# A change to a kernel

A Trainium2 kernel in raw Bass. Each change is traced through the code before it is run; then its result is given, and at the end why.

## The inputs

From the reference program:

~~~python
kernel_name = 'mk_recurrent_d1_jaxref_r4_e15d0d'
_drawn_inputs = setup_inputs
def setup_inputs(seed: int=0):
    np.random.seed(seed)
    _w = jnp.asarray
    def _L0_attn_setup():
        import jax, jax.numpy as jnp
        import numpy as np
        import math
        N_EMBD = 256
        N_HEAD = 16
        HEAD_DIM = N_EMBD // N_HEAD
        BLOCK_SIZE = 512
        ROPE_BASE = 10000.0
        B, T = (4, 512)
        def _rope_cache(n_pos):
            theta = 1.0 / ROPE_BASE ** (jnp.arange(0, HEAD_DIM, 2, dtype=jnp.float32) / HEAD_DIM)
            idx_theta = jnp.arange(n_pos, dtype=jnp.float32)[:, None] * theta[None, :]
            return (jnp.cos(idx_theta), jnp.sin(idx_theta))
        def _apply_rope(x):
            cos, sin = _rope_cache(x.shape[1])
            cos = cos[None, :, None, :]
            sin = sin[None, :, None, :]
            xs = x.reshape(*x.shape[:-1], HEAD_DIM // 2, 2)
            x0, x1 = (xs[..., 0], xs[..., 1])
            out = jnp.stack([x0 * cos - x1 * sin, x1 * cos + x0 * sin], axis=-1)
            return out.reshape(x.shape)
        key = jax.random.key(seed)
        ks = jax.random.split(key, 5)
        x = jax.random.normal(ks[0], (B, T, N_EMBD), dtype=jnp.float32)
        s1 = 1.0 / math.sqrt(N_EMBD)
        W_attn = jax.random.uniform(ks[1], (N_EMBD, 3 * N_EMBD), jnp.float32, -s1, s1)
        b_attn = jax.random.uniform(ks[2], (3 * N_EMBD,), jnp.float32, -s1, s1)
        W_proj = jax.random.uniform(ks[3], (N_EMBD, N_EMBD), jnp.float32, -s1, s1)
        b_proj = jax.random.uniform(ks[4], (N_EMBD,), jnp.float32, -s1, s1)
        return {'x': x, 'W_attn': W_attn, 'b_attn': b_attn, 'W_proj': W_proj, 'b_proj': b_proj}
    _L0_attn_in = _L0_attn_setup()
    def _L0_ffn_setup():
        import jax, jax.numpy as jnp
        import numpy as np
        DIM = 256
        HIDDEN = 768
        SCALE = 1.0 / 127.0
        def _dequant(w_int, dtype):
            return w_int.astype(dtype) * jnp.asarray(SCALE, dtype)
        key = jax.random.key(seed)
        k_x, k_g, k_u, k_d = jax.random.split(key, 4)
        x = jax.random.normal(k_x, (4, 512, DIM), dtype=jnp.float32)
        w_gate = jax.random.randint(k_g, (HIDDEN, DIM), -127, 128, dtype=jnp.int32)
        w_up = jax.random.randint(k_u, (HIDDEN, DIM), -127, 128, dtype=jnp.int32)
        w_down = jax.random.randint(k_d, (DIM, HIDDEN), -127, 128, dtype=jnp.int32)
        return {'x': x, 'w_gate': w_gate, 'w_up': w_up, 'w_down': w_down}
    _L0_ffn_in = _L0_ffn_setup()
    _d = {'L0_attn_x': _L0_attn_in['x'], 'L0_attn_W_attn': _L0_attn_in['W_attn'], 'L0_attn_b_attn': _L0_attn_in['b_attn'], 'L0_attn_W_proj': _L0_attn_in['W_proj'], 'L0_attn_b_proj': _L0_attn_in['b_proj'], 'L0_ffn_w_gate': _L0_ffn_in['w_gate'], 'L0_ffn_w_up': _L0_ffn_in['w_up'], 'L0_ffn_w_down': _L0_ffn_in['w_down']}
    _x0 = _d['L0_attn_x']
    _d['L0_attn_x'] = jax.random.normal(jax.random.fold_in(jax.random.key(seed), 1), (8, 1024, 256), dtype=_x0.dtype)
    del _x0
    return _d
def setup_inputs(seed=0):
    import zlib
    import numpy as np
    out = dict(_drawn_inputs(seed))
    spreads = {}
    factors = {}
    for name, (base, spread) in spreads.items():
        noise = np.random.default_rng([zlib.crc32(name.encode()), seed]).standard_normal(out[name].shape)
        drawn = base * np.exp(spread * noise) if base else spread * noise
        out[name] = jnp.asarray(drawn.astype(out[name].dtype))
    for name, factor in factors.items():
        out[name] = (out[name] * factor).astype(out[name].dtype)
    return out
~~~

## The kernel

This version passes the check below. Parts that the changes do not touch are left out, as marked.

~~~python
import numpy as np
import concourse.bass as bass
from concourse import mybir
from contextlib import ExitStack
B, T, C, H, D, HID = 8, 1024, 256, 16, 16, 768
P = 128
TT = T // P
GROUPS, GH = 4, 4
STEPS = 12
CH = 512
PARTS = 3
MROW = PARTS * D
# ... lines 13 to 20 stand in the diff
QSCALE = 1.0 / 127.0
OUT_UNIT = 16.0
# ... lines 23 to 43 left out
TASKS = {
    0: [("FT", 1), ("DN", 1, 2)],
    1: [("DN", 1, 3)],
    2: [("FT", 0), ("XC", 0)],
    3: [("FP", 0)],
    4: [("UPG", 0, 0), ("UPG", 0, 1)],
# ... lines 50 to 90 left out
    47: [("DN", 1, 1)],
}
# ... lines 93 to 117 stand in the diff
PART_OF = {"HI": "UPU", "LO": "UPU", "FP_G": "FP", "FP_X": "FP"}
def parts_at(engine, kind, slot, half):
    found = []
    for name, late in sorted(LAG[engine].items(), key=lambda item: -item[1]):
        at = 2 * slot + half - late
        if at >= 0 and at % 2 == 0:
            found += [(name,) + t[1:] for t in tasks_at(kind, at // 2) if t[0] == PART_OF.get(name, name)]
    return found
# ... lines 126 to 132 stand in the diff
ORDER = {"pro": PRO, "epi": EPI}
for _kind in ("first", "mid", "last"):
    ORDER[_kind] = [t for slot in range(SLOTS)
                    for t in ([("MX", slot, 0)] if has_max(_kind, slot) else []) + tasks_at(_kind, slot)
                    + ([("MX", slot, 1)] if has_max(_kind, slot) else [])]
# ... lines 138 to 145 left out
        self.base = {"pro": 0, "first": n["pro"], "mid": n["pro"] + n["first"]}
# ... lines 147 to 149 left out
    def at(self, kind, i, event):
        k = self.base[kind] + self.seen[kind].index(event) + 1
        return k + (i - 1) * self.each if kind == "mid" else k
def names_of(kind, t):
    if t[0] == "MX":
        s = max_of(kind, 0, t[1])[2]
        return (0, 1) if t[2] == 0 or s in FULL else ()
# ... lines 157 to 175 stand in the diff
BY = {name: Tally(lambda k, t, name=name: [t] if t[0] in name.split("+") else [])
# ... lines 177 to 181 left out
    before = {"first": None, "mid": ("mid", i - 1), "last": ("mid", B - 2), "epi": ("last", B - 1)}[kind]
    return before and before + (BY["UPG+DN"].seen[before[0]][k],)
def th_buffer(kind, task):
# ... lines 185 to 190 stand in the diff
        return kind, i, ("MT", (g - 1) % GROUPS)
# ... lines 192 to 196 left out
def wait(eng, sem, count):
    if isinstance(count, int) and count <= 0:
        return
    eng.wait_ge(sem, count)
def stand(eng, sem):
    eng.sem_inc(sem, 1)
def build_program(nc, x, w_attn, b_attn, w_proj, b_proj, w_gate_t, w_up_t, w_down_t, rope_cos, rope_sin, out):
# ... lines 204 to 210 stand in the diff
    with ExitStack() as ctx:
        def sb(name, shape, dt):
            return ctx.enter_context(nc.sbuf_tensor(name, shape, dt))
        def sem(name):
            return ctx.enter_context(nc.semaphore(name))
        w16 = sb("w16", [P, 2, 2, 3 * C], fp16)
        w_pr = sb("w_pr", [P, 2, C], fp32)
# ... lines 218 to 222 left out
        b_vc = sb("b_vc", [P, 2], fp32)
        b_pr = sb("b_pr", [P, C], fp32)
        ident = sb("ident", [P, P], fp32)
# ... lines 226 to 229 left out
        xn = sb("xn", [P, TT, C], fp32)
# ... lines 231 to 234 left out
        q_st = sb("q_st", [P, GROUPS, 2, T], fp16)
        k_st = sb("k_st", [P, GROUPS, 2, T], fp16)
        v_pad = sb("v_pad", [P, TT, H, D + 1], fp32)
        pexp = sb("pexp", [P, NSET * GH, CH], fp32)
# ... lines 239 to 248 left out
        ga = sb("ga", [P, 2, CH], fp32)
        ups = sb("ups", [P, 2, CH], fp32)
        hf = sb("hf", [P, 2, CH], fp32)
        g2 = sb("g2", [P, TT, C], fp32)
        cosb = g2[:, 0, :].rearrange("p (a n) -> p a n", a=2)
        sinb = g2[:, 1, :].rearrange("p (a n) -> p a n", a=2)
# ... lines 255 to 263 stand in the diff
        ln6 = sb("ln6", [P, TT, 6], fp32)
        lnv = sb("lnv", [P, TT, 2], fp32)
        lne = sb("lne", [P, TT], fp32)
# ... lines 267 to 273 stand in the diff
        x_in = sem("x_in")
        w_in = {n: sem("w_in_" + n) for n in ("attn", "rope", "bias", "proj", "gate", "up", "down", "bias_v", "rest",
                                              "bias_all")}
        w_ready = sem("w_ready")
        w_high = sem("w_high")
        w_low = sem("w_low")
        w_chain = sem("w_chain")
        b_chain = sem("b_chain")
        b_turned = sem("b_turned")
        b_back = sem("b_back")
        bv_ready = sem("bv_ready")
        bp_chain = sem("bp_chain")
        const_ready = sem("const_ready")
        ones_ready = sem("ones_ready")
        ln_chain = sem("ln_chain")
        xn_ready = sem("xn_ready")
# ... lines 290 to 292 left out
        ring_free = [sem(f"ring_free{b}") for b in range(NRING)]
# ... lines 294 to 301 stand in the diff
        mrow_in = [sem(f"mrow_in{g}") for g in range(GROUPS)]
        st_ready = sem("st_ready")
# ... lines 304 to 313 left out
        so_biased = sem("so_biased")
        so_scaled = sem("so_scaled")
# ... lines 316 to 328 stand in the diff
            eng.tensor_scalar(xn[:, tt, :], xn[:, tt, :], lnv[:, tt, 0:1], rstd[:, tt:tt + 1],
                              ALU.subtract, ALU.mult).then_inc(xn_ready, 1)
        def rstd_steps(eng, kind, i, pause):
            base = LN_EACH * ln_number(kind, i) + 2 * TT
            def step(ins, k):
                ins.then_inc(ln_chain, 1)
                if k < 2 + 4 * NEWTON:
                    eng.wait_ge(ln_chain, base + k)
                    if pause is not None:
                        stand(eng, pause)
            eng.wait_ge(ln_chain, base)
            if pause is not None:
                stand(eng, pause)
            step(eng.tensor_scalar(lne[:, :], lnv[:, :, 1], EPS, None, ALU.add), 1)
            step(eng.tensor_scalar(rstd[:, :].bitcast(i32), lne[:, :].bitcast(i32), -0.5, float(0x5F3759DF),
                                   ALU.mult, ALU.add), 2)
            for it in range(NEWTON):
                k = 2 + 4 * it
                step(eng.tensor_tensor(lnt[:, :], rstd[:, :], rstd[:, :], ALU.mult), k + 1)
                step(eng.tensor_tensor(lnt[:, :], lnt[:, :], lne[:, :], ALU.mult), k + 2)
                step(eng.tensor_scalar(lnt[:, :], lnt[:, :], -0.5, 1.5, ALU.mult, ALU.add), k + 3)
                step(eng.tensor_tensor(rstd[:, :], rstd[:, :], lnt[:, :], ALU.mult), k + 4)
        def bank(kind, task, name=""):
            return BANK[kind, task, name]
        def use(kind, i, task, name=""):
            return USES[bank(kind, task, name)].at(kind, i, (task, name))
        def wait_ready(eng, kind, i, task, name=""):
# ... lines 356 to 365 stand in the diff
        w_raw = {
# ... lines 367 to 372 left out
        def _(sp):
            def store_parts(kind, i, hf_, which):
                for c in range(2):
                    wait_done(sp, kind, i, ("QK", hf_, which, c))
                    stand(sp, sp_stand)
# ... lines 378 to 393 stand in the diff
                return tiles[bass.ds(i, 1)].rearrange("b p t c -> p (b t) c")
            def load_x(i):
                sp.dma_start(xn[:, :, :], batch(x_tiles, i)).then_inc(x_in, 16)
            def store_maxima(kind, i, g):
                wait_done(sp, kind, i, ("MT", g))
                for jj in range(GH):
                    row = SIDE * (jj // 2) + MROW
                    sp.dma_start(q_st[row:row + 2, g, jj % 2, :], mT[2 * jj:2 * jj + 2, :]).then_inc(mrow_in[g], 16)
            def load_xo(i, tp):
                buf = tp % 2
# ... lines 404 to 414 stand in the diff
                    _, hf_, which, c = t
                    if t == [u for u in BY["QK"].seen[kind] if u[1:3] == (hf_, which)][-1]:
                        store_parts(kind, i, hf_, which)
                        if hf_ == 0 and which == 1:
                            for g in range(2):
                                load_stacks(i + 1, g, 2 * i + 3)
# ... lines 421 to 442 stand in the diff
                sp.dma_start(b_qk[:, :], bias_dram.rearrange("o (t p) -> p (o t)", p=P),
                             allow_slow_non_contiguous=True).then_inc(b_back, 16)
                store_parts("pro", 0, 0, 0)
# ... lines 446 to 462 stand in the diff
                for slot in range(SLOTS):
                    for half in range(2):
                        if half == 0 and slot == 0:
# ... lines 466 to 470 left out
                            if kind != "first":
                                load_xo(i - 1, 0)
# ... lines 473 to 483 stand in the diff
                    sp.wait_ge(o_out[buf], 16 * (2 * B + 1))
            run(sp, body, prologue, epilogue)
        @block.tensor
        def _(pe):
# ... lines 488 to 503 left out
            def maxima(kind, i, slot, half):
                _, g, s = max_of(kind, i, slot)
                t_ring = ("MX", slot, half)
                if half == 0:
# ... lines 508 to 514 stand in the diff
                for k, p in enumerate(heads):
# ... lines 516 to 551 left out
            def task(kind, i, t):
# ... lines 553 to 583 left out
                if t[0] in ("UPG", "UPU"):
# ... lines 585 to 589 left out
                    high, low = (xh1, xl1) if c else (xh, xl)
# ... lines 591 to 597 stand in the diff
                    products(dst[:, 0:C], [(hT[:, low, m, tt * P:(tt + 1) * P], w_dn[:, m, :])
                                           for m in range(HID // P) for low in range(2)]).then_inc(ready, 1)
                if t[0] == "YT":
# ... lines 601 to 604 left out
                    for tt in range(4):
                        mm = nc.tensor.transpose(dst[:, tt * P:(tt + 1) * P], yT[:, qc, tt * P:(tt + 1) * P],
# ... lines 607 to 615 stand in the diff
                    for kt in range(2):
                        for t2 in range(2):
                            mm = nc.tensor.transpose(dst[:, kt * 2 * P + t2 * P:kt * 2 * P + (t2 + 1) * P],
# ... lines 619 to 626 stand in the diff
                            mm = nc.tensor.matmul(dst[:, t2 * C:(t2 + 1) * C],
# ... lines 628 to 637 left out
                if t[0] == "BP":
# ... lines 639 to 641 left out
                    for kt in range(2):
                        mm = nc.tensor.matmul(dst[:, 0:C], bv_wide[:, kt, :], w_pr[:, kt, :], start=kt == 0, stop=kt == 1)
# ... lines 644 to 653 stand in the diff
                    if t[0] == "MT":
# ... lines 655 to 662 stand in the diff
                for slot in range(SLOTS):
# ... lines 664 to 681 left out
        def _(act):
# ... lines 683 to 698 left out
            def task(kind, i, t):
# ... lines 700 to 742 left out
                if t[0] == "MT":
                    if kind != "pro":
                        act.wait_ge(mrow_in[(t[1] - 1) % GROUPS], 16 * GH * (i + 1))
# ... lines 746 to 758 stand in the diff
                    g, n = divmod(slot, STEPS)
# ... lines 760 to 766 left out
                            task(kind, i, t)
# ... lines 768 to 774 stand in the diff
            def max_take(kind, i, slot, half):
# ... lines 776 to 816 left out
            def task(kind, i, t):
# ... lines 818 to 835 left out
                if t[0] == "UPG":
                    dve.wait_ge(th_ready, BY["UPG+DN"].at(kind, i, t))
                    wait(dve, h_full, BY["UPG"].at(kind, i, t) - 2)
# ... lines 839 to 845 stand in the diff
                    nc.vector.scalar_tensor_tensor(out=g2[:, 4 * c + tt, :], in0=th[:, th_buffer(kind, t), 0:C],
# ... lines 847 to 867 left out
            def weight_maxima():
                dve.wait_ge(w_in["attn"], 16)
                nc.vector.tensor_reduce(w_top[:, :], w_qkv.rearrange("p k (a n) -> p a k n", a=3), AX.XY,
                                        ALU.max, apply_absolute_value=True).then_inc(scale_chain, 1)
            def scales():
                def step(ins, count):
# ... lines 874 to 895 stand in the diff
                        nc.vector.tensor_scalar(table[:, which, :], table[:, which, :], unit[:, which:which + 1],
                                                None, ALU.mult).then_inc(scale_chain, 1)
# ... lines 898 to 928 stand in the diff
                        if has_max(kind, slot) and names_of(kind, ("MX", slot, half)):
                            max_take(kind, i, slot, half)
                        if half == 0 and slot + 1 < SLOTS:
                            for t in tasks_at(kind, slot + 1):
                                if t[0] == "MT":
# ... lines 934 to 942 stand in the diff
            def mask(i, g, n):
                pool.wait_ge(exp_done, GH * (STEPS * (4 * i + g) + n + 1))
# ... lines 945 to 948 left out
            def task(kind, i, t):
# ... lines 950 to 972 left out
                if t[0] == "LO":
                    _, c, m = t
                    pool.wait_ge(h_high, BY["UPU"].at(kind, i, ("UPU", c, m)))
                    nc.gpsimd.tensor_tensor(hT[:, 1, m, :], hf[:, m % 2, :], hT[:, 0, m, :], ALU.subtract)\
# ... lines 977 to 986 stand in the diff
                    if t[0] == "FP_G":
                        if tp == 3:
                            wait_done(pool, kind, i, ("DN", 1, 3))
                        pool.wait_ge(so_biased, k)
                        nc.gpsimd.tensor_tensor(s, s, g2[:, 2 * tp:2 * tp + 2, :].rearrange("p t c -> p (t c)"),
# ... lines 992 to 1001 stand in the diff
                pool.memset(tri[:, :, :], 0.0).then_inc(const0, 1)
                pool.wait_ge(const0, 4)
                for m in (ident, ident16, identb):
                    pool.affine_select(out=m[:, :], in_=m[:, :], compare_op=ALU.not_equal, fill=1.0, base=0,
                                       pattern=[[-1, P]], channel_multiplier=1).then_inc(const_ready, 1)
                pool.affine_select(out=tri[:, :, :], in_=tri[:, :, :], compare_op=ALU.is_ge, fill=NEG,
# ... lines 1008 to 1025 stand in the diff
                for name, w in (("gate", w_ga), ("up", w_up), ("down", w_dn)):
                    pool.wait_ge(w_in[name], 16)
# ... lines 1028 to 1030 left out
            def body(kind, i):
                for slot in range(SLOTS):
                    for half in range(2):
# ... lines 1034 to 1037 left out
                                mask(i if slot else i - 1, g, n)
                        for t in parts_at("gpsimd", kind, slot, half):
# ... lines 1040 to 1047 stand in the diff
    import concourse.bacc as _bacc
    from concourse import mybir as _mybir
# ... lines 1050 to 1077 left out
~~~

## The check

Each version is built for the chip and then run in the instruction-level simulator with its race detector on. The run must end, and the outputs must be finite and agree with the reference within bounds. A version can fail by a data race, a semaphore race, a deadlock, NaN or inf, wrong values, a read of memory that it has not written, or a refusal by the build. The simulator fills memory that was never written with NaN and refuses most reads of bytes that still belong to an earlier tile.

## Change 1, to the kernel above

~~~diff
--- before.py
+++ after.py
@@ -13,8 +13,7 @@
 SIDE = 64
 LEAD = 16
 NST, NRING, NSET = 3, 4, 3
-Q_PART = (0, 0, 1)
-K_PART = (0, 1, 0)
+STACK_LOADS = 12
 QK_BITS = 5
 QK_SCALE = 4.0 ** QK_BITS
 M_UNIT = 32768.0
@@ -93,25 +92,41 @@
 SLOTS = GROUPS * STEPS
 PRO_LN = [("LNS", p) for p in range(4)] + [("LNR",)] + [("LNA", tt) for tt in range(TT)]
 PRO_IN = ([("TX", 0, 0), ("TX", 1, 0), ("TX", 0, 1), ("TX", 1, 1)]
-          + [("QK", 0, 0, 0), ("QK", 0, 0, 1), ("QK", 0, 1, 0), ("QK", 0, 1, 1), ("V", 0, 0)])
+          + [("QK", 0, 0, 0), ("QK", 0, 0, 1), ("QK", 0, 1, 0), ("QK", 0, 1, 1), ("V", 0, 0), ("BP",)]
+          + [("QK", 1, 0, 0), ("QK", 1, 0, 1), ("QK", 1, 1, 0), ("QK", 1, 1, 1)])
 PRO_MX = [t for a in range(STEPS + 1) for t in (("MX", a, 0), ("MX", a, 1))] + [("MT", 0)] \
     + [t for a in range(STEPS + 1, LEAD) for t in (("MX", a, 0), ("MX", a, 1))]
-PRO_END = [("QK", 1, 0, 0), ("QK", 1, 0, 1), ("QK", 1, 1, 0), ("QK", 1, 1, 1), ("BP",)]
-PRO = PRO_LN + PRO_IN + PRO_MX + PRO_END
-EPI = [("DN", 1, 2), ("DN", 1, 3), ("YT", 3, 1), ("FT", 0), ("FT", 1), ("FP", 0), ("FP", 1),
-       ("FT", 2), ("FT", 3), ("FP", 2), ("FP", 3)]
+PRO = PRO_LN + PRO_IN + PRO_MX
+EPI = [("YT", 3, 1), ("FT", 2), ("FT", 3), ("FP", 2), ("FP", 3)]
+END_TASKS = {
+    29: [("UPG", 1, 0)],
+    30: [("DN", 0, 3)],
+    31: [("UPU", 1, 0)],
+    32: [("UPG", 1, 1)],
+    33: [("MT", 3), ("UPG", 1, 2), ("UPU", 1, 1)],
+    34: [("UPU", 1, 2)],
+    35: [("UPG", 1, 3), ("UPU", 1, 3)],
+    36: [("YT", 1, 1), ("UPG", 1, 4), ("UPU", 1, 4)],
+    37: [("YT", 2, 0), ("UPG", 1, 5), ("UPU", 1, 5)],
+    41: [("YT", 2, 1), ("DN", 1, 0)],
+    42: [("YT", 3, 0), ("DN", 1, 1)],
+    43: [("FT", 0, "end"), ("FT", 1, "end"), ("DN", 1, 2, "end")],
+    44: [("FP", 0, "end")],
+    45: [("DN", 1, 3, "end"), ("FP", 1, "end")],
+}
 def of_next(task):
     return task[0] in ("LNS", "LNR", "LNA", "TX", "QK") or task in (("V", 0, 0), ("MT", 0))
 def of_last(task):
-    return task[0] in ("FT", "FP") or task in (("DN", 1, 2), ("DN", 1, 3), ("YT", 3, 1))
+    return task[-1] != "end" and (task[0] in ("FT", "FP") or task in (("DN", 1, 2), ("DN", 1, 3), ("YT", 3, 1)))
 def tasks_at(kind, slot):
-    return [t for t in TASKS.get(slot, [])
+    tasks = END_TASKS if kind == "last" and slot >= min(END_TASKS) else TASKS
+    return [t for t in tasks.get(slot, [])
             if not (kind == "first" and of_last(t)) and not (kind == "last" and of_next(t))]
 def has_max(kind, slot):
     return kind != "last" or slot + LEAD < SLOTS
 LAG = {
     "scalar": {"TX": 0, "QK": 0, "UPG": 0, "UPU": 0, "V": 0, "DN": 0, "FT": 0, "FP": 0, "MT": 0, "HI": 3},
-    "vector": {"TX": 0, "QK": 0, "UPG": 0, "DN": 0, "YT": 0, "LNS": 1},
+    "vector": {"TX": 0, "QK": 0, "UPG": 0, "DN": 0, "YT": 0, "LNS": 1, "BP": 0},
     "gpsimd": {"LNR": 0, "LNA": 1, "XC": 1, "UPU": 2, "LO": 4, "FP": 2, "FP_G": 3, "FP_X": 4},
     "sync": {"QK": 2, "MT": 1, "FP": 5},
 }
@@ -126,7 +141,7 @@
 def parts_of(engine, tasks):
     return [(name,) + t[1:] for t in tasks for name in LAG[engine] if t[0] == PART_OF.get(name, name)]
 for _lags in LAG.values():
-    for _slot, _tasks in TASKS.items():
+    for _slot, _tasks in list(TASKS.items()) + list(END_TASKS.items()):
         for _t in _tasks:
             for _name, _late in _lags.items():
                 assert _t[0] != PART_OF.get(_name, _name) or 2 * _slot + _late < 2 * SLOTS, _t
@@ -157,19 +172,17 @@
     return () if t[0] in ("LNS", "LNR", "LNA", "XC") else ("",)
 def bank_uses():
     of = {}
-    for kind in ("pro", "mid", "epi"):
+    for kind in ORDER:
         n = 0
         for t in ORDER[kind]:
             for name in names_of(kind, t):
                 of[kind, t, name] = n % NRING
                 n += 1
-    for kind in ("first", "last"):
-        of.update({(kind, t, name): b for (k, t, name), b in of.items() if k == "mid" and t in ORDER[kind]})
     return of
 BANK = bank_uses()
 HID_SCALE = 0.25 * OUT_UNIT * QSCALE ** 3
 NEWTON = 3
-SCALE_STEPS = 16
+SCALE_STEPS = 17
 LN_EACH = 2 * TT + 2 + 4 * NEWTON
 USES = [Tally(lambda k, t, b=b: [(t, name) for name in names_of(k, t) if BANK[k, t, name] == b])
         for b in range(NRING)]
@@ -185,6 +198,8 @@
     return BY["UPG+DN"].seen[kind].index(task) % 2
 def in_body_before(kind, i):
     return {"first": ("pro", 0), "mid": ("mid", i - 1), "last": ("mid", B - 2)}[kind]
+def own_batch(i, task):
+    return i if task[-1] == "end" else i - 1
 def mt_before(kind, i, task):
     g = task[1]
     if g != 1:
@@ -204,7 +219,6 @@
     fp32, bf16, fp16, i32 = mybir.dt.float32, mybir.dt.bfloat16, mybir.dt.float16, mybir.dt.int32
     ALU, ACT, AX = mybir.AluOpType, mybir.ActivationFunctionType, mybir.AxisListType
     parts_dram = nc.dram_tensor("parts_scratch", (2, 2, 2, P, T), fp16).ap()
-    wmax_dram = nc.dram_tensor("weight_maxima_scratch", (P, 3), fp32).ap()
     bias_dram = nc.dram_tensor("bias_scratch", (1, 2 * C), fp32).ap()
     x_tiles = x.rearrange("b (t p) c -> b p t c", p=P)
     out_tiles = out.rearrange("b (t p) c -> b p t c", p=P)
@@ -255,9 +269,12 @@
         xo = sb("xo", [P, 2, 2, C], fp32)
         so = sb("so", [P, 2, 2 * C], fp32)
         b_all = so[:, 0, :].rearrange("p (a n) -> p a n", a=2)
-        w_all = so[:, 1, 0:3 * P]
         w_top = sb("w_top", [P, 3], fp32)
-        b_top = sb("b_top", [P, 2], fp32)
+        b_top = sb("b_top", [P, 3], fp32)
+        top3 = sb("top3", [3, 1], fp32)
+        diag3 = sb("diag3", [3, 3], fp32)
+        ones3 = sb("ones3", [3, P], fp32)
+        nb = sb("nb", [P, TT], fp32)
         top = sb("top", [P, 3], fp32)
         expo = sb("expo", [P, 5], i32)
         unit = sb("unit", [P, 3], fp32)
@@ -267,7 +284,7 @@
         lnt = sb("lnt", [P, TT], fp32)
         rstd = sb("rstd", [P, TT], fp32)
         w_qkv = pexp[:, 2 * GH:2 * GH + 3, :].rearrange("p a n -> p (a n)").rearrange("p (k n) -> p k n", k=2)
-        bv_wide = hf[:, 0, 0:2 * P].rearrange("p (k n) -> p k n", k=2)
+        bv_wide = ga[:, 0, 0:2 * P].rearrange("p (k n) -> p k n", k=2)
         st = ctx.enter_context(nc.psum_tensor("st", [P, NST, CH], fp32))
         ring = ctx.enter_context(nc.psum_tensor("ring", [P, NRING, CH], fp32))
         acc = ctx.enter_context(nc.psum_tensor("acc", [P, CH], fp32))
@@ -294,8 +311,10 @@
         qk_high = sem("qk_high")
         k_const = sem("k_const")
         scale_chain = sem("scale_chain")
-        wmax_out = sem("wmax_out")
-        wmax_in = sem("wmax_in")
+        wmax_turned = sem("wmax_turned")
+        b_zero = sem("b_zero")
+        nb_chain = sem("nb_chain")
+        nb_ready = sem("nb_ready")
         parts_out = [sem("q_parts_out"), sem("k_parts_out")]
         stack_in = [sem(f"stack_in{g}") for g in range(GROUPS)]
         mp_chain = sem("mp_chain")
@@ -316,13 +335,14 @@
         xo_in = [sem(f"xo_in{b}") for b in range(2)]
         o_ready = sem("o_ready")
         o_out = [sem(f"o_out{b}") for b in range(2)]
-        dve_stand, pool_stand, sp_stand = sem("dve_stand"), sem("pool_stand"), sem("sp_stand")
+        dve_stand, pool_stand = sem("dve_stand"), sem("pool_stand")
+        sp_stand, act_stand = sem("sp_stand"), sem("act_stand")
         block = ctx.enter_context(nc.Block())
-        def turn(eng, we, wo, cos, sin, tmp, chain):
+        def turn(eng, we, wo, cos, sin, tmp, chain, base=0):
             for dst, a, b in ((tmp[0], we, cos), (tmp[1], wo, sin), (tmp[2], wo, cos), (tmp[3], we, sin)):
                 last = eng.tensor_tensor(dst, a, b, ALU.mult)
             last.then_inc(chain, 1)
-            eng.wait_ge(chain, 1)
+            eng.wait_ge(chain, base + 1)
             eng.tensor_tensor(we, tmp[0], tmp[1], ALU.subtract)
             return eng.tensor_tensor(wo, tmp[2], tmp[3], ALU.add)
         def normalise(eng, tt):
@@ -356,10 +376,21 @@
             eng.wait_ge(ring_ready[bank(kind, task, name)], use(kind, i, task, name))
         def wait_done(eng, kind, i, task, name=""):
             eng.wait_ge(ring_free[bank(kind, task, name)], use(kind, i, task, name))
+        def load_stack(eng, pause, i, g, which, stores):
+            stack = (q_st, k_st)[which]
+            eng.wait_ge(parts_out[which], 16 * stores)
+            stand(eng, pause)
+            wait(eng, st_ready, STEPS * GH * (4 * i + g - GROUPS + 1))
+            rows = parts_dram[g // 2, which, :, 64 * (g % 2):64 * (g % 2) + 64, :]
+            parted = rows.rearrange("s (p a d) n -> a s d p n", a=2, d=D)
+            for a in range(2):
+                for r, part in enumerate((0, 0, 1) if which == 0 else (0, 1, 0)):
+                    eng.dma_start(stack[SIDE * a + D * r:SIDE * a + D * r + D, g, :, :], parted[a, part])\
+                        .then_inc(stack_in[g], 16)
         def run(engine, body, prologue, epilogue):
             prologue()
             body("first", 0)
-            with engine.Fori(1, B - 1) as i:
+            for i in range(1, B - 1):
                 body("mid", i)
             body("last", B - 1)
             epilogue()
@@ -378,16 +409,8 @@
                 sp.dma_start(parts_dram[hf_, which].rearrange("a p n -> p a n"),
                              parts[:, which, :, :]).then_inc(parts_out[which], 16)
             def load_stacks(i, g, stores):
-                for which, stack, part_of in ((0, q_st, Q_PART), (1, k_st, K_PART)):
-                    sp.wait_ge(parts_out[which], 16 * stores)
-                    stand(sp, sp_stand)
-                    wait(sp, st_ready, STEPS * GH * (4 * i + g - GROUPS + 1))
-                    for s in range(PARTS):
-                        src = parts_dram[g // 2, which, part_of[s], 64 * (g % 2):64 * (g % 2) + 64, :]
-                        sides = src.rearrange("(p a d) n -> a d p n", a=2, d=D)
-                        for a in range(2):
-                            sp.dma_start(stack[SIDE * a + D * s:SIDE * a + D * s + D, g, :, :], sides[a])\
-                                .then_inc(stack_in[g], 16)
+                for which in range(2):
+                    load_stack(sp, sp_stand, i, g, which, stores)
             def batch(tiles, i):
                 if isinstance(i, int):
                     return tiles[i]
@@ -404,11 +427,12 @@
                 sp.wait_ge(o_out[buf], 16 * (2 * i + tp // 2 + 1))
                 stand(sp, sp_stand)
                 sp.dma_start(xo[:, buf, :, :], batch(x_tiles, i)[:, 2 * tp:2 * tp + 2, :]).then_inc(xo_in[buf], 16)
-            def store_out(kind, i, tp):
+            def store_out(kind, i, t):
+                tp = t[1]
                 buf = tp % 2
-                sp.wait_ge(o_ready, 2 + BY["FP"].at(kind, i, ("FP", tp)))
+                sp.wait_ge(o_ready, 2 + BY["FP"].at(kind, i, t))
                 stand(sp, sp_stand)
-                sp.dma_start(batch(out_tiles, i - 1)[:, 2 * tp:2 * tp + 2, :], xo[:, buf, :, :])\
+                sp.dma_start(batch(out_tiles, own_batch(i, t))[:, 2 * tp:2 * tp + 2, :], xo[:, buf, :, :])\
                     .then_inc(o_out[buf], 16)
             def task(kind, i, t):
                 if t[0] == "QK":
@@ -421,22 +445,21 @@
                 if t[0] == "MT":
                     store_maxima(kind, i, t[1])
                 if t[0] == "FP":
-                    store_out(kind, i, t[1])
+                    store_out(kind, i, t)
                     if t[1] < 2:
-                        load_xo(i - 1, t[1] + 2)
+                        load_xo(own_batch(i, t), t[1] + 2)
             def prologue():
+                sp.dma_start(w_qkv, w_attn.rearrange("(k p) n -> p k n", p=P)).then_inc(w_in["attn"], 16)
                 load_x(0)
-                sp.dma_start(w_qkv, w_attn.rearrange("(k p) n -> p k n", p=P)).then_inc(w_in["attn"], 16)
+                sp.dma_start(b_all, b_attn[:, 0:2 * C].rearrange("o (a n) -> o a n", a=2).broadcast_to([P, 2, C]))\
+                    .then_inc(w_in["bias_all"], 16)
                 sp.dma_start(b_row[:, :], b_attn[:, 0:2 * C]).then_inc(w_in["bias"], 16)
                 sp.dma_start(cosb, rope_cos.rearrange("p (a n) -> p a n", a=2)).then_inc(w_in["rope"], 16)
                 sp.dma_start(sinb, rope_sin.rearrange("p (a n) -> p a n", a=2)).then_inc(w_in["rope"], 16)
-                sp.dma_start(b_all, b_attn[:, 0:2 * C].rearrange("o (a n) -> o a n", a=2).broadcast_to([P, 2, C]))\
-                    .then_inc(w_in["bias_all"], 16)
-                sp.wait_ge(scale_chain, 1)
-                sp.dma_start(wmax_dram, w_top[:, :]).then_inc(wmax_out, 16)
-                sp.wait_ge(wmax_out, 16)
-                sp.dma_start(w_all, wmax_dram.rearrange("(o q) a -> o (q a)", o=1).broadcast_to([P, 3 * P]))\
-                    .then_inc(wmax_in, 16)
+                sp.dma_start(b_vc[:, :], b_attn[:, 2 * C:3 * C].rearrange("o (k p) -> p (o k)", p=P),
+                             allow_slow_non_contiguous=True).then_inc(w_in["bias_v"], 16)
+                sp.dma_start(b_pr[:, :], b_proj.broadcast_to([P, C])).then_inc(w_in["rest"], 16)
+                sp.dma_start(w_pr[:, :, :], w_proj.rearrange("(k p) n -> p k n", p=P)).then_inc(w_in["proj"], 16)
                 sp.wait_ge(b_turned, 1)
                 sp.dma_start(bias_dram, b_row[:, :]).then_inc(b_back, 16)
                 sp.wait_ge(b_back, 16)
@@ -446,17 +469,13 @@
                 store_parts("pro", 0, 0, 1)
                 sp.wait_ge(k_const, 1)
                 for g in range(2):
-                    load_stacks(0, g, 1)
-                sp.dma_start(b_vc[:, :], b_attn[:, 2 * C:3 * C].rearrange("o (k p) -> p (o k)", p=P),
-                             allow_slow_non_contiguous=True).then_inc(w_in["bias_v"], 16)
-                sp.dma_start(b_pr[:, :], b_proj.broadcast_to([P, C])).then_inc(w_in["rest"], 16)
-                sp.dma_start(w_pr[:, :, :], w_proj.rearrange("(k p) n -> p k n", p=P)).then_inc(w_in["proj"], 16)
+                    load_stack(sp, sp_stand, 0, g, 0, 1)
                 sp.dma_start(w_raw["gate"], w_gate_t.rearrange("(k p) n -> p k n", p=P)).then_inc(w_in["gate"], 16)
                 sp.dma_start(w_raw["up"], w_up_t.rearrange("(k p) n -> p k n", p=P)).then_inc(w_in["up"], 16)
                 sp.dma_start(w_raw["down"], w_down_t.rearrange("(k p) n -> p k n", p=P)).then_inc(w_in["down"], 16)
-                store_maxima("pro", 0, 0)
                 store_parts("pro", 0, 1, 0)
                 store_parts("pro", 0, 1, 1)
+                store_maxima("pro", 0, 0)
                 for buf in range(2):
                     sp.sem_inc(o_out[buf], 16)
             def body(kind, i):
@@ -473,11 +492,12 @@
                                 load_xo(i - 1, 1)
                         if half == 0 and slot == 3:
                             load_stacks(i, 3, 2 * i + 2)
+                        if kind == "last" and half == 1 and slot == 32:
+                            load_xo(i, 0)
+                            load_xo(i, 1)
                         for t in parts_at("sync", kind, slot, half):
                             task(kind, i, t)
             def epilogue():
-                load_xo(B - 1, 0)
-                load_xo(B - 1, 1)
                 for t in parts_of("sync", EPI):
                     task("epi", B, t)
                 for buf in range(2):
@@ -508,7 +528,7 @@
                     t, k0, w, heads = diag_item(s)
                     if s == 0:
                         batch_of = 0 if kind == "pro" else i + (slot + LEAD) // SLOTS
-                        pe.wait_ge(stack_in[g], 16 * 4 * PARTS * (batch_of + 1))
+                        pe.wait_ge(stack_in[g], 16 * STACK_LOADS * (batch_of + 1))
                 else:
                     t, p = full_item(s)
                     k0, w, heads = 0, CH, (p,)
@@ -591,7 +611,7 @@
                     products(dst, [(w[:, kt, m * P:(m + 1) * P], xpart[:, kt, 0:CH])
                                    for kt in range(2) for xpart in (high, low)]).then_inc(ready, 1)
                 if t[0] == "DN":
-                    _, c, tt = t
+                    c, tt = t[1:3]
                     if tt == 0:
                         pe.wait_ge(h_low, BY["UPU"].at(kind, i, ("UPU", c, HID // P - 1)))
                     dst, ready = take(kind, i, t)
@@ -607,9 +627,11 @@
                                                  ident[:, :])
                     mm.then_inc(ready, 1)
                 if t[0] == "FT":
-                    _, tp = t
-                    if tp == 0:
-                        wait_done(pe, *(("last", B - 1) if kind == "epi" else in_body_before(kind, i)), ("YT", 3, 0))
+                    tp = t[1]
+                    if t == ("FT", 0):
+                        wait_done(pe, *in_body_before(kind, i), ("YT", 3, 0))
+                    if t == ("FT", 0, "end"):
+                        wait_done(pe, kind, i, ("YT", 3, 0))
                     if tp == 2:
                         wait_done(pe, kind, i, ("YT", 3, 1))
                     dst, ready = take(kind, i, t)
@@ -619,8 +641,8 @@
                                                      yn[:, 2 * tp + t2, kt * P:(kt + 1) * P], ident[:, :])
                     mm.then_inc(ready, 1)
                 if t[0] == "FP":
-                    _, tp = t
-                    wait_done(pe, kind, i, ("FT", tp))
+                    tp = t[1]
+                    wait_done(pe, kind, i, ("FT",) + t[1:])
                     dst, ready = take(kind, i, t)
                     for t2 in range(2):
                         for kt in range(2):
@@ -644,10 +666,16 @@
                     mm.then_inc(ready, 1)
             def prologue():
                 pe.wait_ge(const_ready, 3)
+                pe.wait_ge(scale_chain, 1)
+                nc.tensor.transpose(st[0:3, 0, 0:P], w_top[:, :], ident[:, :]).then_inc(wmax_turned, 1)
+                pe.wait_ge(scale_chain, 4)
+                pe.wait_ge(ones_ready, 3)
+                nc.tensor.matmul(st[:, 1, 0:3], ones3[:, :], diag3[:, :], start=True, stop=True)\
+                    .then_inc(wmax_turned, 1)
                 for t in PRO_IN:
                     if t == ("QK", 0, 0, 0):
-                        pe.wait_ge(w_high, 1)
-                        pe.wait_ge(w_low, 1)
+                        pe.wait_ge(w_high, 3)
+                        pe.wait_ge(w_low, 3)
                     task("pro", 0, t)
                 pe.wait_ge(const_ready, 4)
                 for t in PRO_MX:
@@ -655,8 +683,6 @@
                         task("pro", 0, t)
                     elif names_of("pro", t):
                         maxima("pro", 0, t[1], t[2])
-                for t in PRO_END:
-                    task("pro", 0, t)
                 pe.wait_ge(w_ready, 3)
                 wait_done(pe, "pro", 0, ("V", 0, 0))
             def body(kind, i):
@@ -746,13 +772,24 @@
                     nc.scalar.activation(mT[:, :], src[0:2 * GH, :].bitcast(fp16), ACT.Copy)\
                         .then_inc(ring_free[b], 1)
             def prologue():
-                act.wait_ge(w_chain, 2)
-                nc.scalar.activation(w16[:, 0, :, :], w_qkv, ACT.Copy).then_inc(w_high, 1)
+                act.wait_ge(x_in, 16)
+                act.wait_ge(nb_ready, 1)
+                for tt in range(TT):
+                    nc.scalar.activation(xn[:, tt, :], xn[:, tt, :], ACT.Identity, scale=rstd[:, tt:tt + 1],
+                                         bias=nb[:, tt:tt + 1]).then_inc(xn_ready, 1)
+                for which, ready, count in ((2, scale_chain, SCALE_STEPS), (0, w_chain, 2), (1, w_chain, 4)):
+                    cols = slice(which * C, which * C + C)
+                    act.wait_ge(ready, count)
+                    nc.scalar.activation(w16[:, 0, :, cols], w_qkv[:, :, cols], ACT.Copy).then_inc(w_high, 1)
                 for t in parts_of("scalar", PRO):
                     if t == ("QK", 0, 0, 0):
                         act.wait_ge(b_back, 32)
                     if t == ("V", 0, 0):
-                        act.wait_ge(ones_ready, 3)
+                        act.wait_ge(ones_ready, 4)
+                    if t == ("QK", 1, 0, 0):
+                        act.wait_ge(k_const, 1)
+                        for g in range(2):
+                            load_stack(act, act_stand, 0, g, 1, 1)
                     task("pro", 0, t)
             def body(kind, i):
                 for slot in range(SLOTS):
@@ -768,7 +805,8 @@
             def epilogue():
                 copy_acc(B - 1, GROUPS - 1, 1)
                 for t in parts_of("scalar", EPI):
-                    task("epi", B, t)
+                    if t[0] != "FP":
+                        task("epi", B, t)
             run(act, body, prologue, epilogue)
         @block.vector
         def _(dve):
@@ -839,7 +877,7 @@
                     nc.vector.scalar_tensor_tensor(out=ga[:, t[2] % 2, :], in0=th[:, th_buffer(kind, t), :], scalar=1.0,
                                                    in1=src, op0=ALU.add, op1=ALU.mult).then_inc(ring_free[b], 1)
                 if t[0] == "DN":
-                    _, c, tt = t
+                    c, tt = t[1:3]
                     dve.wait_ge(th_ready, BY["UPG+DN"].at(kind, i, t))
                     if kind != "first" and tt == 0:
                         dve.wait_ge(so_scaled, BY["FP"].at(kind, i, ("FP", 2 * c + 1)))
@@ -874,22 +912,26 @@
                     ins.then_inc(scale_chain, 1)
                     dve.wait_ge(scale_chain, count)
                 dve.wait_ge(w_in["bias_all"], 16)
-                step(nc.vector.tensor_reduce(b_top[:, :], b_all, AX.X, ALU.max, apply_absolute_value=True), 2)
-                dve.wait_ge(wmax_in, 16)
-                step(nc.vector.tensor_reduce(top[:, :], w_all.rearrange("p (q a) -> p a q", a=3), AX.X, ALU.max), 3)
-                step(nc.vector.scalar_tensor_tensor(out=top[:, 0:2], in0=b_top[:, :], scalar=1.0 / np.sqrt(C),
-                                                    in1=top[:, 0:2], op0=ALU.mult, op1=ALU.max), 4)
+                step(nc.vector.tensor_reduce(b_top[:, 0:2], b_all, AX.X, ALU.max, apply_absolute_value=True), 2)
+                dve.wait_ge(wmax_turned, 1)
+                step(nc.vector.tensor_reduce(top3[:, :], st[0:3, 0, 0:P], AX.X, ALU.max), 3)
+                dve.wait_ge(const_ready, 1)
+                step(nc.vector.tensor_scalar(diag3[:, :], ident[0:3, 0:3], top3[:, :], None, ALU.mult), 4)
+                dve.wait_ge(wmax_turned, 2)
+                dve.wait_ge(b_zero, 1)
+                step(nc.vector.scalar_tensor_tensor(out=top[:, :], in0=b_top[:, :], scalar=1.0 / np.sqrt(C),
+                                                    in1=st[:, 1, 0:3], op0=ALU.mult, op1=ALU.max), 5)
                 step(nc.vector.tensor_scalar(expo[:, 0:3], top[:, :].bitcast(i32), 23, None,
-                                             ALU.arith_shift_right), 5)
-                step(nc.vector.tensor_tensor(expo[:, 3:4], expo[:, 1:2], expo[:, 0:1], ALU.subtract), 6)
-                step(nc.vector.tensor_scalar(expo[:, 4:5], expo[:, 3:4], 1, None, ALU.arith_shift_right), 7)
+                                             ALU.arith_shift_right), 6)
+                step(nc.vector.tensor_tensor(expo[:, 3:4], expo[:, 1:2], expo[:, 0:1], ALU.subtract), 7)
+                step(nc.vector.tensor_scalar(expo[:, 4:5], expo[:, 3:4], 1, None, ALU.arith_shift_right), 8)
                 one = 2.0 ** 23
                 for which, sign in ((0, 1.0), (1, -1.0)):
                     step(nc.vector.tensor_scalar(unit[:, which:which + 1].bitcast(i32), expo[:, 4:5],
-                                                 sign * one, (127 + QK_BITS) * one, ALU.mult, ALU.add), 8 + which)
-                step(nc.vector.tensor_scalar(expo[:, 2:3], expo[:, 2:3], 20.0, 250.0, ALU.max, ALU.min), 10)
+                                                 sign * one, (127 + QK_BITS) * one, ALU.mult, ALU.add), 9 + which)
+                step(nc.vector.tensor_scalar(expo[:, 2:3], expo[:, 2:3], 20.0, 250.0, ALU.max, ALU.min), 11)
                 step(nc.vector.tensor_scalar(unit[:, 2:3].bitcast(i32), expo[:, 2:3], -one, 257 * one,
-                                             ALU.mult, ALU.add), 11)
+                                             ALU.mult, ALU.add), 12)
                 dve.wait_ge(w_in["rope"], 32)
                 for table in (cosb, sinb):
                     for which in range(2):
@@ -898,31 +940,35 @@
                 nc.vector.tensor_scalar(w_qkv[:, :, 2 * C:3 * C], w_qkv[:, :, 2 * C:3 * C], unit[:, 2:3],
                                         None, ALU.mult).then_inc(scale_chain, 1)
             def prologue():
-                nc.vector.memset(k_st[:, :, :, :].rearrange("p g j n -> p (g j n)").bitcast(fp32),
-                                 float(np.uint32(0x78007800).view(np.float32))).then_inc(k_const, 1)
                 nc.vector.memset(acc[:, :], 0.0)
+                weight_maxima()
                 for p in range(4):
                     stats("pro", 0, p)
-                weight_maxima()
-                rstd_steps(nc.vector, "pro", 0, None)
                 scales()
-                for tt in range(TT):
-                    normalise(nc.vector, tt)
-                dve.wait_ge(w_chain, 2)
-                dve.wait_ge(w_high, 1)
-                nc.vector.tensor_tensor(w16[:, 1, :, :], w_qkv, w16[:, 0, :, :], ALU.subtract).then_inc(w_low, 1)
+                wq = w_qkv[:, :, 0:2 * C].rearrange("p k (a n two) -> p k a n two", a=2, two=2)
+                for which in range(2):
+                    cos, sin = (g2[:, k:k + 1, which * (C // 2):(which + 1) * (C // 2)].broadcast_to([P, 2, C // 2])
+                                for k in range(2))
+                    tmp = [pexp[:, k, 0:C].rearrange("p (k n) -> p k n", k=2) for k in range(4 * which, 4 * which + 4)]
+                    dve.wait_ge(scale_chain, SCALE_STEPS)
+                    turn(dve, wq[:, :, which, :, 0], wq[:, :, which, :, 1], cos, sin, tmp, w_chain, 2 * which)\
+                        .then_inc(w_chain, 1)
+                for number, which in enumerate((2, 0, 1)):
+                    cols = slice(which * C, which * C + C)
+                    dve.wait_ge(w_high, number + 1)
+                    nc.vector.tensor_tensor(w16[:, 1, :, cols], w_qkv[:, :, cols], w16[:, 0, :, cols], ALU.subtract)\
+                        .then_inc(w_low, 1)
                 for t in parts_of("vector", PRO_IN):
+                    if t == ("QK", 0, 0, 0):
+                        dve.wait_ge(w_in["bias_v"], 16)
+                        nc.vector.tensor_copy(bv_wide, b_vc[:, :].rearrange("p (k o) -> p k o", o=1)
+                                              .broadcast_to([P, 2, P])).then_inc(bv_ready, 1)
                     task("pro", 0, t)
                 for t in PRO_MX:
                     if t == ("MX", STEPS, 0):
                         split_maxima("pro", 0, ("MT", 0))
                     if names_of("pro", t) and t[0] == "MX":
                         max_take("pro", 0, t[1], t[2])
-                dve.wait_ge(w_in["bias_v"], 16)
-                nc.vector.tensor_copy(bv_wide, b_vc[:, :].rearrange("p (k o) -> p k o", o=1).broadcast_to([P, 2, P]))\
-                    .then_inc(bv_ready, 1)
-                for t in PRO_END:
-                    task("pro", 0, t)
             def body(kind, i):
                 for slot in range(SLOTS):
                     for half in range(2):
@@ -934,9 +980,32 @@
                                     split_maxima(kind, i, t)
                         for t in parts_at("vector", kind, slot, half):
                             task(kind, i, t)
+            def finish(t):
+                tp = t[1]
+                k = BY["FP"].at("epi", B, t)
+                b = bank("epi", t)
+                s = so[:, tp % 2, :]
+                s2 = s.rearrange("p (t c) -> p t c", t=2)
+                dve.wait_ge(o_ready, k)
+                wait_ready(dve, "epi", B, t)
+                nc.vector.scalar_tensor_tensor(out=s2, in0=ring[:, b, :].rearrange("p (t c) -> p t c", t=2),
+                                               scalar=1.0 / OUT_UNIT,
+                                               in1=b_pr[:, :].rearrange("p (o c) -> p o c", o=1)
+                                               .broadcast_to([P, 2, C]), op0=ALU.mult, op1=ALU.add)\
+                    .then_inc(so_biased, 1)
+                dve.wait_ge(so_biased, k)
+                nc.vector.tensor_tensor(s, s, g2[:, 2 * tp:2 * tp + 2, :].rearrange("p t c -> p (t c)"), ALU.mult)\
+                    .then_inc(so_scaled, 1)
+                dve.wait_ge(so_scaled, k)
+                dve.wait_ge(xo_in[tp % 2], 16 * (2 * (B - 1) + tp // 2 + 1))
+                o = xo[:, tp % 2, :, :].rearrange("p t c -> p (t c)")
+                nc.vector.tensor_tensor(o, o, s, ALU.add).then_inc(o_ready, 1)
             def epilogue():
                 for t in parts_of("vector", EPI):
                     task("epi", B, t)
+                for t in EPI:
+                    if t[0] == "FP":
+                        finish(t)
             run(dve, body, prologue, epilogue)
         @block.gpsimd
         def _(pool):
@@ -977,10 +1046,11 @@
                         .then_inc(h_low, 1)
                 if t[0] in ("FP", "FP_G", "FP_X"):
                     tp = t[1]
-                    k = BY["FP"].at(kind, i, ("FP", tp))
+                    whole = ("FP",) + t[1:]
+                    k = BY["FP"].at(kind, i, whole)
                     s = so[:, tp % 2, :]
                     if t[0] == "FP":
-                        wait_done(pool, kind, i, t)
+                        wait_done(pool, kind, i, whole)
                         s2 = s.rearrange("p (t c) -> p t c", t=2)
                         nc.gpsimd.tensor_tensor(s2, s2, b_pr[:, :].rearrange("p (o c) -> p o c", o=1)
                                                 .broadcast_to([P, 2, C]), ALU.add).then_inc(so_biased, 1)
@@ -992,10 +1062,11 @@
                                                 ALU.mult).then_inc(so_scaled, 1)
                     if t[0] == "FP_X":
                         pool.wait_ge(so_scaled, k)
-                        pool.wait_ge(xo_in[tp % 2], 16 * (2 * (i - 1) + tp // 2 + 1))
+                        pool.wait_ge(xo_in[tp % 2], 16 * (2 * own_batch(i, t) + tp // 2 + 1))
                         o = xo[:, tp % 2, :, :].rearrange("p t c -> p (t c)")
                         nc.gpsimd.tensor_tensor(o, o, s, ALU.add).then_inc(o_ready, 1)
             def prologue():
+                pool.memset(b_top[:, 2:3], 0.0).then_inc(b_zero, 1)
                 pool.memset(ident[:, :], 0.0).then_inc(const0, 1)
                 pool.memset(ident16[:, :], 0.0).then_inc(const0, 1)
                 pool.memset(identb[:, :], 0.0).then_inc(const0, 1)
@@ -1008,18 +1079,20 @@
                                    base=0, pattern=[[0, 2], [-1, P]], channel_multiplier=1).then_inc(const_ready, 1)
                 pool.memset(v_pad[:, :, 0:8, D:D + 1], 1.0).then_inc(ones_ready, 1)
                 pool.memset(v_pad[:, :, 8:16, D:D + 1], 1.0).then_inc(ones_ready, 1)
+                pool.memset(ones3[:, :], 1.0).then_inc(ones_ready, 1)
+                nc.gpsimd.memset(k_st[:, :, :, :].rearrange("p g j n -> p (g j n)").bitcast(fp32),
+                                 float(np.uint32(0x78007800).view(np.float32))).then_inc(k_const, 1)
+                rstd_steps(nc.gpsimd, "pro", 0, pool_stand)
+                pool.wait_ge(ln_chain, LN_EACH)
+                nc.gpsimd.tensor_tensor(nb[:, :], lnv[:, :, 0], rstd[:, :], ALU.mult).then_inc(nb_chain, 1)
+                pool.wait_ge(nb_chain, 1)
+                nc.gpsimd.tensor_scalar(nb[:, :], nb[:, :], -1.0, None, ALU.mult).then_inc(nb_ready, 1)
                 pool.wait_ge(scale_chain, SCALE_STEPS)
-                pool.wait_ge(w_in["attn"], 16)
-                wv = w_qkv[:, :, 0:2 * C].rearrange("p k (n two) -> p k n two", two=2)
-                cos, sin = (g2[:, k:k + 1, :] for k in range(2))
-                tmp = [pexp[:, k, :].rearrange("p (k n) -> p k n", k=2) for k in range(4)]
-                turn(pool, wv[:, :, :, 0], wv[:, :, :, 1], cos.broadcast_to([P, 2, C]), sin.broadcast_to([P, 2, C]),
-                     tmp, w_chain).then_inc(w_chain, 1)
                 pool.wait_ge(w_in["bias"], 16)
                 bv = b_row[:, :].rearrange("p (n two) -> p n two", two=2)
                 turn(pool, bv[:, :, 0], bv[:, :, 1], g2[0:1, 0, :], g2[0:1, 1, :],
-                     [pexp[0:1, 4 + k, 0:C] for k in range(4)], b_chain).then_inc(b_turned, 1)
-                pool.wait_ge(ones_ready, 2)
+                     [hf[0:1, 0, 0:C], hf[0:1, 1, 0:C], ups[0:1, 0, 0:C], ups[0:1, 1, 0:C]], b_chain).then_inc(b_turned, 1)
+                pool.wait_ge(ones_ready, 3)
                 pool.tensor_scalar(v_pad[:, :, :, D:D + 1].rearrange("p t h o -> p (t h) o"),
                                    v_pad[:, :, :, D:D + 1].rearrange("p t h o -> p (t h) o"), unit[:, 2:3], None, ALU.mult)\
                     .then_inc(ones_ready, 1)
@@ -1040,8 +1113,6 @@
                             task(kind, i, t)
             def epilogue():
                 mask(B - 1, GROUPS - 1, STEPS - 1)
-                for t in parts_of("gpsimd", EPI):
-                    task("epi", B, t)
             run(pool, body, prologue, epilogue)
 _OUT = ((B, T, C), "float32")
 def kernel(**inputs):
~~~

### Trace

1. Hunks in order.
 - Constants: `Q_PART`/`K_PART` go, `STACK_LOADS = 12` comes.
 - Task tables: `("BP",)` and the `QK 1` tasks move ahead of the prologue maxima, `EPI` shrinks, `END_TASKS` replaces slots 29 and up of "last", vector `LAG` gains BP.
 - `bank_uses` numbers every kind by itself; `SCALE_STEPS` 17; `own_batch`.
 - The DRAM bounce for weight maxima goes; `top3`, `diag3`, `ones3`, `nb` and column 2 of `b_top` come; `bv_wide` moves from `hf` to `ga`.
 - New semaphores; `turn` takes `base`; `load_stack` is shared; `Fori` becomes a Python range.
 - SP: load order, the prologue's k stack loads move to ACT, the epilogue's first two `xo` loads move to slot 32.
 - PE: a transpose and a matmul into `st` banks 0 and 1. ACT: prologue normalise, weights split in thirds. DVE: weight turn, `finish`. Pool: rstd, `nb`, the `k_st` memset.

2. Scale chain: does 17 match? `weight_maxima` gives 1, `b_top` 2, `top3` 3, `diag3` 4, `top` 5, `expo` 6, 7, 8, `unit` 9 and 10, clamp 11, `unit[:,2]` 12, four rope halves 16, the V columns 17. It matches, and each step waits for its own number.

3. Are the new PE operands legal and written? The transpose reads `w_top` [128,3] after `scale_chain` 1 and `ident` after `const_ready` 3, giving [3,128] in `st` bank 0. DVE waits `wmax_turned` 1 and reduces to `top3` [3,1]. `diag3` is `ident[0:3,0:3]` times `top3`. The matmul waits `scale_chain` 4 and `ones_ready` 3 (the third memset is `ones3`); its [128,3] lands in bank 1, each row holding the three maxima. By then the bank 0 read is finished, so no bank is shared at once. The `top` step has one PSUM input, which matches the Trainium skill's PSUM page: a second PSUM input would read as zeros. `b_top[:,2:3]` is zeroed by Pool before `b_zero` 1. Later score writes to `st` follow PE's `w_high` 3, which follows `scale_chain` 17, hence after both reads.

4. Weight turn on DVE. `wq[:, :, which, :, 0]` is [P,2,128], cos is broadcast to [P,2,128], tmp holds 256 columns of `pexp` rows 0..3, then 4..7; `w_qkv` is rows 8..10. Disjoint. Counts: which 0 reaches 1, waits 1, ends at 2; which 1 with base 2 reaches 3, waits 3, ends at 4. ACT waits 17 on `scale_chain`, then `w_chain` 2 and 4, giving `w_high` 1, 2, 3; DVE waits `number + 1` and gives `w_low` 1, 2, 3. PE waits 3 and 3. The VectorE page warns that same-engine read-after-write needs a semaphore; `eng.wait_ge(chain, base + 1)` sits between products and their use.

5. Prologue LN: stale `rstd`? DVE stats give `ln_chain` 16, Pool's 14 steps end at 30 = `LN_EACH`, and `pool.wait_ge(ln_chain, LN_EACH)` precedes `nb`. `nb` is mean times rstd, negated after `nb_chain` 1. ACT waits `nb_ready` and computes x·rstd − mean·rstd in place; the stats reads finished before that. Eight `xn_ready` increments remain.

6. Does the prologue cycle? ACT waits Pool's `nb_ready`; Pool waits DVE stats, issued before `scales()`. DVE waits PE's turn; PE needs Pool memsets that precede `rstd_steps`. DVE then needs `w_high` from ACT, already past `nb_ready`. Pool's bias turn needs 17 only. SP waits `b_turned` after all early loads. ACT's load before `QK 1` waits `parts_out[1]` 16, from SP's store after ACT's own `QK 0 1`. No cycle. SP's `store_maxima` now follows `store_parts 1`, matching ACT's order.

7. Pool's bias turn writes row 0 of `hf` and `ups`; ACT's `b_back` 32 lies behind `b_turned`, so later writers follow. `bv_wide` in `ga` is read by PE for BP, which DVE consumes before its body UPG writes `ga`. Where `w_raw` lies is left out.

8. Stack loads: 2 sides × 3 rows × 2 = 12, each 16. `parted[a, part]` is [16,2,T], as the destination. Both queues add to `stack_in[g]`, but PE waits the full 192, the only value the DMA page allows to mean landed. `k_const` is waited for on both queues.

9. Integer `i`: `batch` tests for int; `wait` skips counts ≤ 0. `th` parity: mid has 12 UPG + 8 DN = 20; first 18; last 22. All even, so a buffer carries across kinds.

10. End tasks in "last". LO of m=2 (slot 34) is at half-index 72, before Pool's UPU m=4 at 74 reuses `hf`; Pool's UPU m=2 at 70 precedes ACT's m=4 at 72. FP 1 on sync: 90 + 5 = 95 < 96, so the assert holds. `FT 0 end` waits `YT 3 0` of the same body; FP waits `("FT",) + t[1:]`. ACT's unpacking of the three-element FT and FP tuples is left out. The slots of YT 0, FP 2 and FP 3 are left out too.

11. `xo`: at slot 32, batch 7 waits `o_out` at 16·15: one initial plus 14 stores of batches 0..6. After FP 0 is stored, `load_xo(7, 2)` waits 256 = 16·16. `finish` waits `xo_in` 256. The tail wait 16·17 is reached.

12. Can `finish` confuse shared counts? FP numbers 29, 30 are the end FPs on Pool, 31, 32 are on DVE. `finish` of 31 waits `o_ready` 31, which covers only FP 29. Could DVE's `so_biased` increment satisfy Pool's wait for 30? Pool's FP 1 parts lie at half-indices 92, 93, 94, ahead of its epilogue `mask(B - 1, GROUPS - 1, STEPS - 1)`. DVE waits for PE's FP 2, behind FT 2, `YT 3 1` and the last group's accumulation. If the accumulation's last step waits on that mask, Pool is finished first. The mask body is left out, so this closes only in part. DVE's own reads of `g2` rows 4..7 follow `YT 3 1`, which DVE did after `DN 1 3`.

13. Epilogue banks: YT 0, FT 1 and 2, FP 2 in 3, FP 3 in 0 after the YT is freed. `finish` frees no bank, and no later take needs one. Pool and ACT both skip FP there, so `so` has one writer.

14. Weighing: no printed line gives a certain fault. The riskiest new access is `finish` sharing `so_biased`, `so_scaled` and `o_ready` with Pool. It is held by Pool's program order before the last mask and by `wait_ready(dve, "epi", B, t)`; a semaphore race there is the main residual risk, then an unpack in hidden lines. The forecast is a pass.

Verdict before the run: it passes the check (chance of passing: 71 in 100).

### Result

The version passed the check. It also gave the right result on a Trainium2 chip.

## Why change 1 passed

A near version deadlocked:

~~~text
DeadlockException: Deadlock detected!
simulate(): machine quiescent with 7 timeline(s) still parked — deadlock:
  Core 0: PE is stuck at I-13937 (EventSemaphore, just before kernel.py:522): mrow_in3 (Sem151) is 448 and must be >= 512. Everything found on this core that adds to it has run; SP I-1041 (DMACopy, kernel.py:424) is the last in program order.
  Core 0: DVE is stuck at I-23284 (EventSemaphore, just before kernel.py:877): th_ready (Sem159) is 154 and must be >= 155. ACT I-19248 (Activation, kernel.py:753) would add 1, but comes 3 instructions after I-19243, where ACT is stuck; 5 more instructions would add to it.
[cut]
~~~

From that version to this one:

~~~diff
--- before.py
+++ after.py
@@ -104,5 +104,5 @@
     31: [("UPU", 1, 0)],
     32: [("UPG", 1, 1)],
-    33: [("UPG", 1, 2), ("UPU", 1, 1)],
+    33: [("MT", 3), ("UPG", 1, 2), ("UPU", 1, 1)],
     34: [("UPU", 1, 2)],
     35: [("UPG", 1, 3), ("UPU", 1, 3)],
~~~

The easiest place to break was the hand-written table that replaces the schedule. `tasks = END_TASKS if kind == "last" and slot >= min(END_TASKS) else TASKS` drops every ordinary task from slot 29 on, so each task still needed must be listed again. `("MT", 3)` is one: `of_next` excuses only `("MT", 0)`, and with `has_max` true up to slot 31, group 3's maxima still run in the last batch.

`33: [("MT", 3), ("UPG", 1, 2), ("UPU", 1, 1)]` keeps it right. SP's part falls at half-index 67, five half-slots before group 3's scores start at slot 36 (half-index 72).

The near version lacks that entry. Each `MT` makes GH = 4 transfers of 16 on `mrow_in[g]`, 64 in all. For g = 3, "first" and six "mid" bodies give 7 × 64 = 448; the eighth batch needs 512. The message shows exactly this: `mrow_in3` is 448, must be at least 512, and every adder has run. PE's wait itself is in left-out lines. DVE's `th_ready` wait for 155 hangs on a stuck ACT and is likely downstream.

The rule is from the code, confirmed by the message: a wait needs an increment that is issued.

The trace in hindsight. No step decided the real risk. Step 10 checked the end tasks' buffers and lags but not whether `END_TASKS` relists every dropped task; `("MT", 3)` appears in no step.

Step 6 is false in "Pool's bias turn needs 17 only": the code also has `pool.wait_ge(w_in["bias"], 16)`, which SP's early load meets, so no cycle follows. Step 2's "each step waits for its own number" holds only for the `step` calls, 2 to 12: `weight_maxima`, the four rope halves and the V columns raise `scale_chain` with no such wait, and the later waits for `SCALE_STEPS` cover them.

Steps 7, 10, 11 and 12 rested in part on left-out lines (`w_raw`, ACT's unpacking, slots, the mask body). The pass settles for the simulator step 12's doubt over the counts that `finish` shares with Pool, and step 10's over ACT's three-element tuples.

To carry over. When a separate task table replaces the tail of a schedule for the last iteration, list every dropped task that the filters still keep, and recount each semaphore those tasks raise against the last iteration's wait.
